# A change to a kernel

A Trainium2 kernel in raw Bass. Each change is traced through the code before it is run; then its result is given, and at the end why.

## The inputs

The reference program's inputs, by name, type and shape:

~~~text
x: float32 [8, 256, 256]
ctx_1024: float32 [8, 256, 256]
mask_Bx1x1xS2_ik0: int32 [8, 1, 1, 256]
L0_attn_w_qkv: float32 [256, 768]
L0_attn_w_out: float32 [256, 256]
L0_attn_bandha_gate: float32 [16, 8]
L0_xattn_Wq: float32 [256, 256]
L0_xattn_bq: float32 [256]
L0_xattn_Wk: float32 [256, 256]
L0_xattn_bk: float32 [256]
L0_xattn_Wv: float32 [256, 256]
L0_xattn_bv: float32 [256]
L0_xattn_Wo: float32 [256, 256]
L0_xattn_bo: float32 [256]
L0_ffn_Wr: float32 [256, 8]
L0_ffn_W1: float32 [8, 256, 1024]
L0_ffn_W2: float32 [8, 1024, 256]
~~~

## The kernel

This version passes the check below. Parts that the changes do not touch are left out, as marked.

~~~python
from contextlib import ExitStack
import concourse.bass as bass
from concourse import mybir
F32 = mybir.dt.float32
BF16 = mybir.dt.bfloat16
F16 = mybir.dt.float16
I32 = mybir.dt.int32
ALU = mybir.AluOpType
ACT = mybir.ActivationFunctionType
X = mybir.AxisListType.X
PMAX = bass.bass_isa.ReduceOp.max
P = 128
B, S, D = 8, 256, 256
H, HD = 16, 16
KT = D // P
TT = S // P
E, F = 8, 1024
FT = F // P
EPS = 1e-5
CAUSAL_FILL = -1e30
MASKED_SCORE = -1e9
# ... lines 22 to 27 stand in the diff
PAIRS = (BLOCKS - SINGLES) // 2
SPLIT = ALL_PAIRS - PAIRS
NTILE = PAIRS + SINGLES
COLUMNS = ALL_PAIRS + SINGLES
assert 2 * PAIRS + SINGLES == BLOCKS and SINGLES - E <= 2 * SPLIT
ROOM = B * S + TILE
# ... lines 34 to 38 left out
G = P // HD
# ... lines 40 to 71 left out
def wait(eng, sem, value):
    if value <= 0:
        return
    eng.wait_ge(sem, value)
class Steps:
    def __init__(self, eng, sem, per_batch, batch):
        self.eng, self.sem, self.count, self.end = eng, sem, batch * per_batch, per_batch
        self.n = 0
    def link(self, instruction):
        self.n += 1
        assert self.n <= self.end
        instruction.then_inc(self.sem, 1)
        wait(self.eng, self.sem, self.count + self.n)
    def done(self):
        assert self.n == self.end
class Router:
# ... lines 88 to 100 stand in the diff
        self.owner_f = sb("owner_f", [P, COLUMNS], F32)
        self.tile_scale = sb("tile_scale", [P, 2, COLUMNS], F32)
        self.odd = sb("odd", [P, E], F32)
        self.odd_rank = sb("odd_rank", [P, E], F32)
        self.odds = sb("odds", [P, 1], F32)
# ... lines 106 to 116 stand in the diff
        self.below = sb("below", [P, E, E], F32)
        self.rows = sb("rows", [P, B * S // TILE], F32)
        self.tile_no = sb("tile_no", [P, COLUMNS], F32)
        self.tiles = sb("tiles", [P, E], F32)
        self.first = sb("first", [P, E], F32)
        self.behind = sb("behind", [P, E], F32)
        self.rest = sb("rest", [P, E], I32)
        self.owner = sb("owner", [P, COLUMNS], I32)
# ... lines 125 to 133 stand in the diff
            return ctx.enter_context(nc.sbuf_tensor(f"{name}_{n}", shape, dt))
        self.name, self.cross = name, cross
        def sem(n):
            return ctx.enter_context(nc.semaphore(f"{name}_{n}"))
# ... lines 138 to 167 left out
        self.ln_done = sem("ln_done")
# ... lines 169 to 173 left out
        self.wts_in = sem("wts_in")
        self.wq_in = self.wts_in if cross else sem("wq_in")
        self.wk_in = self.wts_in if cross else sem("wk_in")
        self.wq = sb("wq", [P, KT, D], F32)
# ... lines 178 to 184 stand in the diff
        self.qf = sb("qf", [P, KT, S], F32)
        self.kf = sb("kf", [P, KT, S], F32)
        self.qp = sb("qp", [P, 3, KT, S], BF16)
        self.kp = sb("kp", [P, 3, KT, S], BF16)
# ... lines 189 to 191 left out
        self.mx = sb("mx", [P, TT if cross else TT + 1, H], F32)
# ... lines 193 to 198 left out
        self.an = sb("an", [P, TT, D], F32)
        self.aT = self.xT if cross else sb("aT", [P, KT, S], F32)
# ... lines 201 to 233 left out
        R = Router(nc, outer)
# ... lines 235 to 239 left out
def attention(nc, ctx, R, x, ctx_in, mask, w_q1, w_k1, w_v1, w_o1, gate_raw, wqT, bq, wkT, bk, wvT, bv,
              woT, bo, w_r, w_1, w_2):
    def sb(n, shape, dt):
        return ctx.enter_context(nc.sbuf_tensor(n, shape, dt))
    def sem(n):
        return ctx.enter_context(nc.semaphore(n))
    A = Stream(nc, ctx, R, "self", False)
    C = Stream(nc, ctx, R, "cross", True)
# ... lines 248 to 252 left out
    more = sb("more", [P, E, B * S // TILE], F32)
    before = sb("before", [P, E, E], F32)
    passed = sb("passed", [P, ALL_PAIRS, E], F32)
    skipped = sb("skipped", [P, ALL_PAIRS, E], F32)
    owner_f = R.owner_f
# ... lines 258 to 266 stand in the diff
    power = sb("power", [P, E * 2], F32)
    expert_no_i = sb("expert_no_i", [P, E], I32)
    x2, zeros, below = R.x2, R.zeros, R.below
# ... lines 270 to 277 left out
    rank = sb("rank", [P, TT, E], F32)
    chosen = sb("chosen", [P, TT, E], BF16)
    at = sb("at", [P, TT, E], F32)
# ... lines 281 to 287 stand in the diff
    pm = ctx.enter_context(nc.psum_tensor("pm", [P, 2, 512], F32))
    ps = ctx.enter_context(nc.psum_tensor("ps", [P, 2, 512], F32))
    pv = ctx.enter_context(nc.psum_tensor("pv", [P, 2, 512], F32))
    mrow_i = stage[0:B, 0:S].bitcast(I32)
    mrow = stage[0:B, S:2 * S]
    mres = stage[0:B, 2 * S:3 * S]
    mparts = stage[0:B, 3 * S:3 * S + 3 * S // 2].bitcast(BF16).rearrange("b (s t) -> b s t", s=3)
    mparts_d = nc.dram_tensor("mask_parts", (3, B, S), BF16, kind="Internal").ap()
# ... lines 296 to 305 left out
    mask_written = sem("mask_written")
# ... lines 307 to 320 left out
    gate_weights = sem("gate_weights")
    chosen_ready = sem("chosen_ready")
    places_full = sem("places_full")
# ... lines 324 to 329 stand in the diff
    logits_full = sem("logits_full")
    dve_setup = sem("dve_setup")
    block = ctx.enter_context(nc.Block())
    def schedule(iteration):
        for i in range(B + 2):
            iteration(i, i % 2)
    def has(i, shift):
        return 0 <= i + shift < B
    @block.sync
    def _(sp):
        def load_weights(T, wq, wk, wv, wo):
            for dst, src, loaded in ((raw[:, 2 * T.cross], wq, T.wq_in), (raw[:, 2 * T.cross + 1], wk, T.wk_in),
                                     (T.wv[:], wv, T.wts_in), (T.wo[:], wo, T.wts_in)):
                sp.dma_start(dst, src.rearrange("(k p) n -> p k n", p=P)).then_inc(loaded, 16)
        def load_bias(dst, src):
            for half in range(KT):
                with nc.allow_non_contiguous_dma(reason="once, 1 KB"):
                    sp.dma_start(dst[half * (P // KT):(half + 1) * (P // KT)],
                                 src[:, half].rearrange("(p k) -> p k", k=KT)).then_inc(C.wts_in, 16)
        def load_src(T, src, b, full):
            wait(sp, full, b)
            sp.dma_start(T.src, src[b].rearrange("(t p) d -> p t d", p=P)).then_inc(T.src_in, 16)
        def stack(T, b, par, split, parts, of, dst, stacked):
            wait(sp, split, b + 1)
            wait(sp, st_full, T.through(b - 2))
            for place, part in enumerate(of):
                rows = dst[HD * place:HD * (place + 1), par].rearrange("f (g k) t -> f g (k t)", g=G)
                sp.dma_start(rows, parts[:, part].rearrange("p k t -> p (k t)")).then_inc(stacked, 16)
# ... lines 358 to 369 left out
        sp.dma_start(A.src, x[0].rearrange("(t p) d -> p t d", p=P)).then_inc(A.src_in, 16)
# ... lines 371 to 375 left out
        load_bias(C.bq, bq)
        load_bias(C.bk, bk)
        sp.dma_start(C.bv[:], bv.partition_broadcast(P)).then_inc(C.wts_in, 16)
# ... lines 379 to 389 stand in the diff
                wait(sp, st_full, C.through(b - 2))
                if i == 1:
                    sp.wait_ge(const_ready, 2)
                    sp.wait_ge(mask_written, 16)
                rows = mparts_d[:, b, :].unsqueeze(1).to_broadcast((3, H, S))
                sp.dma_start(C.ks[STACK:STACK + MASK_ROWS, 1 - odd], rows).then_inc(mask_stacked, 16)
# ... lines 396 to 398 left out
            if has(i, -1):
                bring_q(C, i - 1, 1 - odd)
            if i == 0:
                sp.wait_ge(dve_setup, 1)
                sp.dma_start(mparts_d.rearrange("s b t -> b s t"), mparts[:]).then_inc(mask_written, 16)
                bring_q(A, 1, 1)
            if has(i, 0):
                stack_max(A, i, odd)
                load_context(i)
            if has(i, 1):
                if i > 0:
                    bring_q(A, i + 1, 1 - odd)
                bring_k(A, i + 1, 1 - odd)
            if has(i, -1):
                stack_max(C, i - 1, 1 - odd)
            if i == B:
                sp.wait_ge(rest_ready, 1)
# ... lines 416 to 422 stand in the diff
        sp.wait_ge(placed, 5)
        expert = sp.value_load(R.owner[0:1, 0:1], min_val=0, max_val=E - 1)
        sp.dma_start(R.raw1[:, 0].rearrange("p (k n) -> p k n", k=KT),
                     w_1[bass.ds(expert, 1)].rearrange("o (k p) n -> p (o k) n", p=P)).then_inc(R.w1_in[0], 16)
        sp.wait_ge(mask_written, 16 * 2)
    @block.gpsimd
    def _(pool):
        setup = Steps(pool, pool_setup, 100, 0)
        setup.link(pool.memset(identf[:], 0.0))
        setup.link(pool.affine_select(out=identf[:], in_=identf[:], compare_op=ALU.not_equal, fill=1.0, base=0,
                                      pattern=[[-1, P]], channel_multiplier=1))
# ... lines 434 to 436 left out
        setup.link(pool.affine_select(out=identb[:], in_=identb[:], compare_op=ALU.not_equal, fill=1.0, base=0,
                                      pattern=[[-1, P]], channel_multiplier=1))
        setup.link(pool.affine_select(out=tri_qk[:], in_=tri_qk[:], compare_op=ALU.is_ge, fill=CAUSAL_FILL,
                                      base=0, pattern=[[-1, P]], channel_multiplier=1))
        setup.link(pool.affine_select(out=tri_kq[:], in_=tri_kq[:], compare_op=ALU.is_ge, fill=CAUSAL_FILL,
                                      base=0, pattern=[[1, P]], channel_multiplier=-1))
        setup.link(pool.memset(zeros[:], 0.0))
        setup.link(pool.memset(R.run[:], 0.0))
        setup.link(pool.memset(below[:], 1.0))
        setup.link(pool.affine_select(out=below[:], in_=below[:], compare_op=ALU.is_gt, fill=0.0, base=0,
                                      pattern=[[1, E], [-1, E]], channel_multiplier=0))
        setup.link(pool.memset(all_ones[:], 1.0))
        setup.link(pool.affine_select(out=upper[:], in_=all_ones[:], compare_op=ALU.is_gt, fill=0.0, base=0,
                                      pattern=[[1, P]], channel_multiplier=-1))
        setup.link(pool.iota(rows_i[:], pattern=[[TILE, B * S // TILE]], base=P, channel_multiplier=0))
# ... lines 452 to 460 stand in the diff
        setup.link(pool.tensor_copy(R.room[:], R.room_i[:]))
        pool.drain().then_inc(const_ready, 1)
        pool.wait_ge(A.src_in, 16)
        pool.tensor_copy(A.res[:], A.src).then_inc(A.res_copied, 1)
# ... lines 465 to 469 left out
        def split_q(T, b):
# ... lines 471 to 474 left out
            c.link(pool.tensor_tensor(T.qf[:], T.qf[:], T.qp[:, 0], ALU.subtract))
            c.link(pool.tensor_copy(T.qp[:, 1], T.qf[:]))
            c.done()
            pool.tensor_tensor(T.qp[:, 2], T.qf[:], T.qp[:, 1], ALU.subtract).then_inc(T.q_split, 1)
        def split_k(T, b):
# ... lines 480 to 483 left out
            c.link(pool.tensor_tensor(T.kf[:], T.kf[:], T.keep.unsqueeze(1).to_broadcast((P, KT, S)), ALU.mult))
            c.link(pool.tensor_copy(T.kp[:, 0], T.kf[:]))
            c.link(pool.tensor_tensor(T.kf[:], T.kf[:], T.kp[:, 0], ALU.subtract))
            c.link(pool.tensor_copy(T.kp[:, 1], T.kf[:]))
            c.done()
            pool.tensor_tensor(T.kp[:, 2], T.kf[:], T.kp[:, 1], ALU.subtract).then_inc(T.k_split, 1)
        pool.wait_ge(C.wts_in, 16 * 11)
        def iteration(i, odd):
            if has(i, -1):
                split_k(C, i - 1)
            if has(i, 0) and i > 0:
# ... lines 495 to 508 stand in the diff
                wait(pool, A.ln_done, i)
                wait(pool, C.res_done, i - 1)
                pool.tensor_tensor(C.res[:], A.out[:], C.bo[:].unsqueeze(1).to_broadcast((P, TT, D)), ALU.add)\
                    .then_inc(C.res_copied, 1)
            if i == B:
# ... lines 514 to 526 stand in the diff
        pe.wait_ge(ident_ready, 1)
        def transpose(T, src, dst_full):
            for k in range(KT):
                for t in range(TT):
                    o = (k * TT + t) * P
                    last = pe.transpose(T.pp[:, o:o + P], src[:, t, k * P:(k + 1) * P], identf[:])
# ... lines 533 to 539 left out
        def values(T, b, before, count):
            wait(pe, before, count)
            for t in range(TT):
                o = T.pp[:, t * D:(t + 1) * D]
# ... lines 544 to 616 left out
        def transpose_weighted(T, b, half, before, count):
            wait(pe, pv_evac, 2 * T.order(b) + half + 1)
            wait(pe, before, count)
# ... lines 620 to 643 left out
        def places(b):
# ... lines 645 to 648 left out
            rows = chosen[:].rearrange("p t e -> p (t e)")
# ... lines 650 to 704 left out
        def iteration(i, odd):
            for s in range(H + LAG):
# ... lines 707 to 722 left out
                if has(i, -1):
# ... lines 724 to 729 left out
                    if s == C_TOKENS_T:
                        wait(pe, A.ln_done, b + 1)
# ... lines 732 to 736 left out
            for s in range(H + LAG):
# ... lines 738 to 756 left out
                if has(i, -2) and s == X2_T:
                    wait(pe, C.ln_done, i - 1)
# ... lines 759 to 766 left out
        pe.wait_ge(max_read, C.through(B - 1))
        fill(pm[:, 0, 0:P], FILL_END)
    @block.scalar
    def _(act):
# ... lines 771 to 776 left out
        def copy(dst, src, full, b, evac):
            wait(act, full, b + 1)
            act.copy(dst, src).then_inc(evac, 1)
# ... lines 780 to 809 left out
        def evac_weighted(T, b, half):
            wait(act, pv_full, T.head(b, 8 * (half + 1)))
            wait(act, T.weights_full, 2 * b - 1 + half)
# ... lines 813 to 831 left out
        for at_place, part in enumerate(K_PARTS):
            rows = A.ks[HD * at_place:HD * (at_place + 1), 0].rearrange("f (g k) t -> f g (k t)", g=G)
            act.dma_start(rows, A.kp[:, part].rearrange("p k t -> p (k t)")).then_inc(A.k_stacked, 16)
# ... lines 835 to 837 left out
        act.activation(C.bq[:], C.bq[:], ACT.Copy, scale=D ** -0.5).then_inc(placed, 1)
# ... lines 839 to 847 left out
        def load_matrix(e, m):
# ... lines 849 to 851 left out
            src = (w_1, w_2)[m][bass.ds(e, 1)]
            dst = stage.rearrange("p (k n) -> p k n", k=(KT, FT)[m])
            act.dma_start(dst, src.rearrange("o (k p) n -> p (o k) n", p=P)).then_inc(stage_in, 16)
# ... lines 855 to 859 left out
        def iteration(i, odd):
            for s in range(H + LAG):
# ... lines 862 to 875 left out
                if has(i, 0) and s == (MOVE if i > 0 else 7):
                    if i == 0:
                        act.wait_ge(dve_setup, 1)
                        act.wait_ge(mask_written, 16)
# ... lines 880 to 911 left out
    def _(dve):
        setup = Steps(dve, dve_chain, 100, 0)
# ... lines 914 to 929 left out
        def split_k(T, b):
# ... lines 931 to 938 left out
            dve.tensor_tensor(T.kp[:, 2], T.kf[:], T.kp[:, 1], ALU.subtract).then_inc(T.k_split, 1)
# ... lines 940 to 947 left out
        def split_max(T, b):
# ... lines 949 to 958 left out
            dve.tensor_tensor(T.np[:, :, 2], T.nr[:], T.np[:, :, 1], ALU.subtract).then_inc(T.nm_split, 1)
        def normalise(T, b, half):
            wait(dve, T.weights_full, 2 * b + half + 1)
# ... lines 962 to 969 left out
        def split_q(T, b):
# ... lines 971 to 973 left out
            dve.tensor_tensor(T.qp[:, 2], T.qf[:], T.qp[:, 1], ALU.subtract).then_inc(T.q_split, 1)
        def split_first(T):
# ... lines 976 to 980 left out
            dve.tensor_tensor(T.qp[:, 2], T.qf[:], T.qp[:, 1], ALU.subtract).then_inc(T.q_split, 1)
# ... lines 982 to 988 left out
        def residual(T, b):
            wait(dve, T.o_full, b + 1)
            wait(dve, T.res_copied, b + 1)
            wait(dve, T.ln_done, b)
# ... lines 993 to 1001 left out
        def layernorm(T, b, readers):
# ... lines 1003 to 1017 left out
            last.then_inc(T.ln_done, 1)
# ... lines 1019 to 1032 left out
        def route(b, step):
# ... lines 1034 to 1042 left out
            if step == 1:
# ... lines 1044 to 1050 left out
                c.link(dve.tensor_tensor(eq[:], other, own, ALU.is_equal))
                c.link(dve.tensor_tensor(eq[:], eq[:], below[:].unsqueeze(1).to_broadcast((P, TT, E, E)), ALU.mult))
            if step == 2:
                c.link(dve.tensor_tensor(gt[:], gt[:], eq[:], ALU.add))
                c.link(dve.tensor_reduce(rank[:], gt[:], X, ALU.add))
                wait(dve, places_full, b)
                dve.tensor_scalar(chosen[:], rank[:], float(TOP), None, ALU.is_lt).then_inc(chosen_ready, 1)
                for k in range(TOP):
                    last = dve.tensor_scalar(R.pick[:, k, bass.ds(b * TT, TT)], rank[:], float(k), None, ALU.is_equal)
                c.link(last)
            if step == 3:
                wait(dve, places_full, b + 1)
                place = rank[:]
                c.link(dve.tensor_tensor(place, C.pp[:, 0:TT * E].rearrange("p (t e) -> p t e", e=E),
                                         R.run[:].unsqueeze(1).to_broadcast((P, TT, E)), ALU.add))
                dve.tensor_tensor(R.run[:], R.run[:], C.pp[:, TT * E:(TT + 1) * E], ALU.add).then_inc(places_read, 1)
                c.link(dve.tensor_tensor(at[:], place, R.room[:].unsqueeze(1).to_broadcast((P, TT, E)), ALU.add))
            if step == 4:
                wait(dve, places_read, b + 1)
                for k in range(TOP):
                    last = dve.tensor_tensor(pw[:, k], R.pick[:, k, bass.ds(b * TT, TT)], at[:], ALU.mult)
# ... lines 1072 to 1078 stand in the diff
            if step == 5:
                for k in range(TOP):
                    last = dve.tensor_tensor(pw[:, k], R.pick[:, k, bass.ds(b * TT, TT)], g[:], ALU.mult)
                c.link(last)
                c.link(dve.tensor_reduce(R.wk[:, :, bass.ds(b * TT, TT)], pw[:], X, ALU.add))
                c.done()
        def measure(e, m, s):
            n = 2 * e + m
            if s == H:
                wait(dve, stage_in, 16 * (n + 1))
                dve.tensor_reduce(largest[:, n:n + 1], stage, X, ALU.max, apply_absolute_value=True)\
                   .then_inc(largest_ready, 1)
        def end(T, b, s, readers):
            if s == WEIGHTED[T.cross]:
                normalise(T, b, 0)
            if s == WEIGHTED[T.cross] + 1:
                normalise(T, b, 1)
            if s == OUT[T.cross]:
                residual(T, b)
            if s == NORM[T.cross]:
# ... lines 1099 to 1158 left out
        dve.wait_ge(places_read, B)
        def over(table, shape):
            return table.to_broadcast(shape)
        setup.link(dve.tensor_tensor(more[:], over(R.run[:].unsqueeze(2), (P, E, B * S // TILE)),
                                 over(R.rows[:].unsqueeze(1), (P, E, B * S // TILE)), ALU.is_gt))
        setup.link(dve.tensor_reduce(R.tiles[:], more[:], X, ALU.add))
        setup.link(dve.tensor_tensor(before[:], over(R.tiles[:].unsqueeze(1), (P, E, E)), R.below[:], ALU.mult))
        setup.link(dve.tensor_reduce(R.first[:], before[:], X, ALU.add))
        setup.link(dve.tensor_tensor(R.behind[:], R.first[:], R.tiles[:], ALU.add))
        paired = slice(0, ALL_PAIRS)
        setup.link(dve.tensor_tensor(passed[:], over(R.behind[:].unsqueeze(1), (P, ALL_PAIRS, E)),
                                 over(R.tile_no[:, paired].unsqueeze(2), (P, ALL_PAIRS, E)), ALU.is_le))
        setup.link(dve.tensor_reduce(owner_f[:, paired], passed[:], X, ALU.add))
        dve.tensor_scalar(R.owner[:, paired], owner_f[:, paired], float(E - 1), None, ALU.min).then_inc(owner_ready, 1)
        setup.link(dve.tensor_tensor(skipped[:], passed[:], over(R.tiles[:].unsqueeze(1), (P, ALL_PAIRS, E)), ALU.mult))
        setup.link(dve.tensor_reduce(start[:], skipped[:], X, ALU.add))
        setup.link(dve.tensor_tensor(start[:], R.tile_no[:, paired], start[:], ALU.subtract))
        setup.link(dve.tensor_scalar(some[:], owner_f[:, paired], float(E), float(TILE), ALU.is_lt, ALU.mult))
        setup.link(dve.tensor_tensor(start[:], start[:], some[:], ALU.mult))
        setup.link(dve.scalar_tensor_tensor(source_f[:], owner_f[:, paired], float(ROOM), start[:], ALU.mult, ALU.add))
        dve.tensor_copy(R.source[:, paired], source_f[:])
        setup.link(dve.tensor_scalar(owner_f[:, paired], owner_f[:, paired], float(E - 1), None, ALU.min))
        setup.link(dve.tensor_tensor(passed[:], over(owner_f[:, paired].unsqueeze(2), (P, ALL_PAIRS, E)),
                                 over(R.expert_no[:].unsqueeze(1), (P, ALL_PAIRS, E)), ALU.is_equal))
        for m in range(2):
            setup.link(dve.tensor_tensor(skipped[:], passed[:],
# ... lines 1185 to 1190 stand in the diff
    def sem(n):
        return ctx.enter_context(nc.semaphore(n))
    XT = TILE // P
    SPREAD = 6
    GROUP = 4
    identf = sb("ident2", [P, P], F32)
    tile_no, first, behind, owner, source, rest = R.tile_no, R.first, R.behind, R.owner, R.source, R.rest
    gs = sb("gs2", [P, NT], F32)
    pw = sb("pw2", [P, TOP, NT, E], F32)
    wk = R.wk
# ... lines 1201 to 1219 stand in the diff
    w1 = sb("w1", [P, 2, 2, KT, F], F16)
    w2 = sb("w2", [P, 3, 2, FT, D], F16)
    unscale = sb("unscale2", [P, E], F32)
    factor = sb("factor", [P, TOP, NT], F32)
    xT = sb("xTt", [P, 2, 2, KT, TILE], F16)
    hid = sb("hid", [P, 2, 2, FT, TILE], F16)
    yt = sb("yt", [P, 2, XT, D], F32)
    yg = sb("yg", [P, NT, TOP, D], F32)
    y = sb("y", [P, NT, D], F32)
    st = sb("fst", [P, NT, 6], F32)
    mv = sb("fmv", [P, NT, 2], F32)
    ve = sb("fve", [P, NT], F32)
    lnv = sb("flnv", [P, NT], F32)
    y0 = sb("fy0", [P, NT], F32)
    yy = sb("fyy", [P, NT], F32)
    rstd = sb("frstd", [P, NT], F32)
    ph = ctx.enter_context(nc.psum_tensor("ph", [P, 4, 512], F32))
    py = ctx.enter_context(nc.psum_tensor("py", [P, 2, 512], F32))
    pt = ctx.enter_context(nc.psum_tensor("pt", [P, 512], F32))
    tables = sem("tables")
# ... lines 1240 to 1247 stand in the diff
    w1_low = sem("w1_low")
    w2_high = sem("w2_high")
    w2_low = sem("w2_low")
# ... lines 1251 to 1259 left out
    gathered = [sem(f"gathered{s}") for s in range(NT // GROUP)]
# ... lines 1261 to 1272 left out
    def column(j):
        if j < 3 * SPREAD:
            return j // 3 * 2 + j % 3 if j % 3 < 2 else ALL_PAIRS + j // 3
        j -= 3 * SPREAD
        return 2 * SPREAD + j if j < PAIRS - 2 * SPREAD else ALL_PAIRS + SPREAD + j - (PAIRS - 2 * SPREAD)
    def blocks(j):
        return XT if column(j) < PAIRS else 1
    def stored_blocks(j):
        return sum(blocks(i) for i in range(j % 2, j + 1, 2))
    @block.sync
    def _(sp):
        def load_w1(j):
            wait(sp, w1_low, j - 1)
            expert = sp.value_load(owner[0:1, bass.ds(column(j), 1)], min_val=0, max_val=E - 1)
            sp.dma_start(raw1[:, j % 2].rearrange("p (k n) -> p k n", k=KT),
                         w_1[bass.ds(expert, 1)].rearrange("o (k p) n -> p (o k) n", p=P))\
              .then_inc(w1_in[j % 2], 16)
        def load_w2(j):
            if j >= 2:
                low_w2_done(sp, j - 2)
            expert = sp.value_load(owner[0:1, bass.ds(column(j), 1)], min_val=0, max_val=E - 1)
            sp.dma_start(raw2[:, j % 2].rearrange("p (k n) -> p k n", k=FT),
                         w_2[bass.ds(expert, 1)].rearrange("o (k p) n -> p (o k) n", p=P))\
# ... lines 1296 to 1330 stand in the diff
            count = sp.value_load(stores[0:1, u:u + 1], min_val=16 * SPREAD, max_val=16 * stored_blocks(NTILE - 2 + u))
            sp.wait_ge(y_stored[u], count)
            sp.sem_inc(R.home_ticks)
        for s in range(NT // GROUP):
            for k in range(TOP):
                rows = R.home_d[k * B * S + s * GROUP * P:k * B * S + (s + 1) * GROUP * P]
                sp.dma_start(yg[:, s * GROUP:(s + 1) * GROUP, k], rows.rearrange("(t p) d -> p t d", p=P))\
                  .then_inc(gathered[s], 16)
        for s in range(NT // GROUP):
# ... lines 1340 to 1342 left out
        for u in range(2):
            sp.wait_ge(y_stored[u], 16 * stored_blocks(NTILE - 2 + u))
        sp.wait_ge(stored, 16 * NT // GROUP)
    @block.gpsimd
    def _(pool):
        c = Steps(pool, tables, 100, 0)
        c.link(pool.memset(identf[:], 0.0))
        c.link(pool.affine_select(out=identf[:], in_=identf[:], compare_op=ALU.not_equal, fill=1.0, base=0,
                                  pattern=[[-1, P]], channel_multiplier=1))
        c.link(pool.memset(weight[:], 16.0))
        pairs = weight[:, 0:3 * SPREAD].rearrange("p (n k) -> p n k", k=3)[:, :, 0:2]
# ... lines 1354 to 1367 stand in the diff
        schedule(step)
    @block.tensor
    def _(pe):
        nothing = R.zeros[:].bitcast(BF16)
# ... lines 1372 to 1374 left out
        def transpose(j, u, i):
            pe.wait_ge(x_in[u], 16 * (i + 1))
            wait(pe, xT_evac, j)
            for k in range(KT):
                for t in range(blocks(j)):
                    o = (k * XT + t) * P
                    last = pe.transpose(pt[:, o:o + P], xin[:, u, t, k * P:(k + 1) * P], identf[:])
            last.then_inc(t_done, 1)
        def hidden(j, u, i):
            n_rows = blocks(j) * P
# ... lines 1385 to 1407 left out
        def step(j, u, i):
# ... lines 1409 to 1416 left out
    def _(act):
        def high_w1(j):
            wait(act, w1_in[j % 2], 16 * (j // 2 + 1))
            wait(act, h_full, 4 * (j - 1))
            act.activation(w1[:, j % 2, 0].rearrange("p k n -> p (k n)"), raw1[:, j % 2], ACT.Identity,
                           scale=scale[:, 0, column(j):column(j) + 1]).then_inc(w1_high, 1)
        def high_w2(j):
            wait(act, w2_in[j % 2], 16 * (j // 2 + 1))
            wait(act, m2_done, j - 2)
            act.activation(w2[:, j % 3, 0].rearrange("p k n -> p (k n)"), raw2[:, j % 2], ACT.Identity,
                           scale=scale[:, 1, column(j):column(j) + 1]).then_inc(w2_high, 1)
        def step(j, u, i):
# ... lines 1429 to 1448 left out
        schedule(step)
# ... lines 1450 to 1454 left out
        for s in range(NT // GROUP):
            sl = slice(s * GROUP, (s + 1) * GROUP)
# ... lines 1457 to 1462 left out
        normalise(NT // GROUP - 1)
    @block.vector
    def _(dve):
        c = Steps(dve, dve_chain, 200, 0)
# ... lines 1467 to 1499 stand in the diff
            for m in range(2):
                c.link(dve.tensor_tensor(matched[:, :, 0:E], match[:, :, 0:E],
                                             over(R.scale[:, :, m].unsqueeze(1), (P, SINGLES, E)), ALU.mult))
                c.link(dve.tensor_reduce(R.tile_scale[:, m, alone], matched[:, :, 0:E], X, ALU.add))
            dve.drain().then_inc(lone_scaled, 1)
        def used_tiles():
            dve.wait_ge(tables_ready, 1)
            c.link(dve.tensor_scalar(lone[:], behind[:, E - 1:E], -float(PAIRS), 0.0, ALU.add, ALU.max))
            c.link(dve.scalar_tensor_tensor(lone[:], lone[:], 2.0, R.odds[:], ALU.mult, ALU.add))
            spread = used[:, 0:3 * SPREAD].rearrange("p (n k) -> p n k", k=3)
            pairs, singles = 2 * SPREAD, 3 * SPREAD + PAIRS - 2 * SPREAD
            c.link(dve.tensor_scalar(spread[:, :, 0:2], tile_no[:, 0:pairs].rearrange("p (n k) -> p n k", k=2),
                                     behind[:, E - 1:E], None, ALU.is_lt))
            c.link(dve.tensor_scalar(spread[:, :, 2], tile_no[:, 0:SPREAD], lone[:, 0:1], None, ALU.is_lt))
            c.link(dve.tensor_scalar(used[:, 3 * SPREAD:singles], tile_no[:, pairs:PAIRS], behind[:, E - 1:E], None,
                                     ALU.is_lt))
            c.link(dve.tensor_scalar(used[:, singles:NTILE], tile_no[:, SPREAD:SINGLES], lone[:, 0:1], None, ALU.is_lt))
            c.link(dve.tensor_tensor(used[:], used[:], tile_no[:, 0:NTILE], ALU.mult))
            c.link(dve.tensor_reduce(ends[:], used[:], X, ALU.max))
            c.link(dve.tensor_scalar(used[:], tile_no[:, 0:NTILE], ends[:, 0:1], None, ALU.is_le))
# ... lines 1520 to 1535 left out
        def evac_x(j, u):
            dve.wait_ge(t_done, j + 1)
            wait(dve, h_full, 4 * (j - 1))
            rows = slice(0, blocks(j) * P)
            tile = pt[:].rearrange("p (k t) -> p k t", k=KT)[:, :, rows]
            dve.tensor_scalar(xT[:, u, 0, :, rows], tile, X_SCALE, None, ALU.mult).then_inc(x_high, 1)
# ... lines 1542 to 1544 left out
        def low_hidden(j, u):
            for f in range(FT // 2):
                dve.wait_ge(relu_done, 4 * j + f + 1)
                rows = slice(0, blocks(j) * P)
                dve.scalar_tensor_tensor(hid[:, u, 1, 2 * f:2 * f + 2, rows],
                                         ph[:, f].rearrange("p (f t) -> p f t", f=2)[:, :, rows],
                                         0.0, hid[:, u, 0, 2 * f:2 * f + 2, rows], ALU.max, ALU.subtract)\
                   .then_inc(low_done, 1)
        def evac_y(j, u, i):
# ... lines 1554 to 1556 left out
            dve.tensor_copy(yt[:, u, 0:blocks(j)], py[:, u].rearrange("p (t d) -> p t d", t=XT)[:, 0:blocks(j)]).then_inc(y_evac, 1)
        def low_w1(j):
            wait(dve, w1_high, j + 2)
            dve.scalar_tensor_tensor(w1[:, j % 2, 1].rearrange("p k n -> p (k n)"), raw1[:, j % 2],
                                     scale[:, 0, column(j):column(j) + 1], w1[:, j % 2, 0].rearrange("p k n -> p (k n)"),
                                     ALU.mult, ALU.subtract).then_inc(w1_low, 1)
        def low_w2(j):
            wait(dve, w2_high, j + 1)
            dve.scalar_tensor_tensor(w2[:, j % 3, 1].rearrange("p k n -> p (k n)"), raw2[:, j % 2],
                                     scale[:, 1, column(j):column(j) + 1], w2[:, j % 3, 0].rearrange("p k n -> p (k n)"),
                                     ALU.mult, ALU.subtract).then_inc(w2_low, 1)
        for k in range(KT):
            dve.wait_ge(w1_high, k + 1)
# ... lines 1570 to 1576 stand in the diff
                evac_x(j + 1, 1 - u)
            if j == 0:
                low_w1(1)
                single_scales()
# ... lines 1581 to 1583 left out
            if j + 2 < NTILE:
# ... lines 1585 to 1587 left out
            if j + 1 < NTILE:
# ... lines 1589 to 1591 left out
        schedule(step)
        evac_y(NTILE - 1, (NTILE - 1) % 2, (NTILE - 1) // 2)
        def finish(s):
            sl = slice(s * GROUP, (s + 1) * GROUP)
# ... lines 1596 to 1602 left out
        for s in range(NT // GROUP):
            sl = slice(s * GROUP, (s + 1) * GROUP)
            dve.wait_ge(gathered[s], 16 * TOP)
# ... lines 1606 to 1654 left out
~~~

## The check

Each version is built for the chip and then run in the instruction-level simulator with its race detector on. The run must end, and the outputs must be finite and agree with the reference within bounds. A version can fail by a data race, a semaphore race, a deadlock, NaN or inf, wrong values, a read of memory that it has not written, or a refusal by the build. The simulator fills memory that was never written with NaN and refuses most reads of bytes that still belong to an earlier tile.

## Change 1, to the kernel above

~~~diff
--- before.py
+++ after.py
@@ -22,6 +22,7 @@
 TOP = 2
 NT = B * TT
 TILE = 256
+ROW = 272
 BLOCKS = B * S * TOP // P + E - 1
 ALL_PAIRS = BLOCKS // 2
 SINGLES = E + 1
@@ -88,13 +89,16 @@
     def __init__(self, nc, ctx):
         def sb(n, shape, dt):
             return ctx.enter_context(nc.sbuf_tensor(n, shape, dt))
-        self.homes = sb("homes", [P, TOP, NT], I32)
+        self.homes_i = sb("homes_i", [P, TOP, NT], I32)
+        self.homes = sb("homes", [P, TOP, NT], F32)
+        self.nowhere = sb("nowhere", [P, 1], I32)
+        self.single_f = sb("single_f", [P, 2, SINGLES], F32)
         self.slot = sb("slot", [P, TOP, TT], I32)
         self.x2 = sb("x2", [P, NT, D], F32)
         self.pick = sb("pick", [P, TOP, NT, E], F32)
         self.wk = sb("wk", [P, TOP, NT], F32)
         self.run = sb("run", [P, E], F32)
-        self.zeros = sb("zeros", [P, D], F32)
+        self.zeros = sb("zeros", [P, ROW], F32)
         self.unscale = sb("unscale", [P, E, 2], F32)
         self.scale = sb("scale", [P, E, 2], F32)
         self.expert_no = sb("expert_no", [P, E], F32)
@@ -106,11 +110,10 @@
         def sem(n):
             return ctx.enter_context(nc.semaphore(n))
         self.raw1 = sb("raw1", [P, 2, KT * F], F32)
-        self.xin = sb("xin", [P, 2, TILE // P, D], F32)
+        self.xin = sb("xin", [P, 2, TILE // P, ROW], F32)
         self.w1_in = [sem("w1_in0"), sem("w1_in1")]
         self.x_in = [sem("x_in0"), sem("x_in1")]
         self.scattered = sem("scattered")
-        self.named = sem("named")
         self.slot_ready = sem("slot_ready")
         self.home_ticks = sem("home_ticks")
         self.source_f = sb("source_f", [P, ALL_PAIRS], F32)
@@ -125,9 +128,8 @@
         self.source = sb("source", [P, COLUMNS], I32)
         self.room_i = sb("room_i", [P, E], I32)
         self.room = sb("room", [P, E], F32)
-        self.home_d = nc.dram_tensor("home_y", (TOP * B * S + E * ROOM + TILE, D), F32, kind="Internal").ap()
-        self.name_d = nc.dram_tensor("home_of_row", (E * ROOM + TILE, 1), I32, kind="Internal").ap()
-        self.xs_d = nc.dram_tensor("sorted_x", (E * ROOM + TILE, D), F32, kind="Internal").ap()
+        self.home_d = nc.dram_tensor("home_y", (TOP * B * S + NTILE * TILE, D), F32, kind="Internal").ap()
+        self.xs_d = nc.dram_tensor("sorted_x", (E * ROOM + TILE, ROW), F32, kind="Internal").ap()
 class Stream:
     def __init__(self, nc, ctx, R, name, cross):
         def sb(n, shape, dt):
@@ -178,7 +180,7 @@
         self.wk = sb("wk", [P, KT, D], F32)
         self.wv = sb("wv", [P, KT, D], F32)
         self.wo = sb("wo", [P, KT, D], F32)
-        self.src = R.xin[:, cross]
+        self.src = R.xin[:, cross, :, 0:D]
         self.xT = sb("xT", [P, KT, S], F32)
         self.cT = sb("cT", [P, KT, S], F32) if cross else self.xT
         self.res = sb("res", [P, TT, D], F32)
@@ -258,9 +260,13 @@
     start = sb("start", [P, ALL_PAIRS], F32)
     some = sb("some", [P, ALL_PAIRS], F32)
     source_f = R.source_f
+    key_owner = sb("key_owner", [P, 2 * E], F32)
+    key_source = sb("key_source", [P, 2 * E], F32)
+    key = sb("key", [P, 2 * E], F32)
     rows_i = sb("rows_i", [P, B * S // TILE], I32)
     tile_no_i = sb("tile_no_i", [P, COLUMNS], I32)
     stage = R.raw1[:, 0]
+    named = R.raw1[:, 1, 0:TOP * TT * ROW].rearrange("p (k t d) -> p k t d", k=TOP, t=TT)
     raw = R.raw1[:, 1].rearrange("p (m k n) -> p m k n", m=4, k=KT)
     largest = sb("largest", [P, E * 2], F32)
     largest_all = sb("largest_all", [P, E * 2], F32)
@@ -281,7 +287,6 @@
     pw = sb("pw", [P, TOP, TT, E], F32)
     slot_f = sb("slot_f", [P, TOP, TT], F32)
     slot = R.slot
-    unnamed = sb("unnamed", [P, (E * ROOM + TILE) // P], I32)
     wr = sb("wr", [P, KT, E], F32)
     x2T = sb("x2T", [P, KT, S], F32)
     p = sb("p", [P, 2 * FOUR, 2 * S], F32)
@@ -324,6 +329,7 @@
     places_read = sem("places_read")
     rest_ready = sem("rest_ready")
     cleared = sem("cleared")
+    carried = sem("carried")
     owner_ready = sem("owner_ready")
     slot_ready = R.slot_ready
     scattered = R.scattered
@@ -379,11 +385,9 @@
         sp.dma_start(C.bo[:], bo.partition_broadcast(P)).then_inc(C.wts_in, 16)
         bring_q(A, 0, 0)
         def iteration(i, odd):
-            if i == 1:
-                sp.dma_start(R.name_d.rearrange("(p n) o -> p (n o)", p=P), unnamed[:]).then_inc(cleared, 16)
             if i == B:
                 sp.dma_start(R.xs_d[E * ROOM:E * ROOM + TILE].rearrange("(n p) d -> p n d", p=P),
-                             zeros[:].unsqueeze(1).to_broadcast((P, TILE // P, D))).then_inc(mask_written, 16)
+                             zeros[:].unsqueeze(1).to_broadcast((P, TILE // P, ROW))).then_inc(mask_written, 16)
             if has(i, -1):
                 b = i - 1
                 bring_k(C, b, 1 - odd)
@@ -416,7 +420,7 @@
                 for e in range(E):
                     row = sp.value_load(R.rest[0:1, e:e + 1], min_val=0, max_val=E * ROOM - P - S)
                     sp.dma_start(R.xs_d[bass.ds(row, P + S)].rearrange("(n p) d -> p n d", p=P),
-                                 R.zeros[:].unsqueeze(1).to_broadcast((P, (P + S) // P, D))).then_inc(cleared, 16)
+                                 R.zeros[:].unsqueeze(1).to_broadcast((P, (P + S) // P, ROW))).then_inc(cleared, 16)
         schedule(iteration)
         sp.wait_ge(owner_ready, 1)
         sp.wait_ge(largest_ready, 2 * E)
@@ -452,9 +456,10 @@
         setup.link(pool.tensor_copy(R.rows[:], rows_i[:]))
         setup.link(pool.iota(tile_no_i[:], pattern=[[1, COLUMNS]], base=0, channel_multiplier=0))
         setup.link(pool.tensor_copy(R.tile_no[:], tile_no_i[:]))
-        setup.link(pool.iota(R.homes[:], pattern=[[B * S, TOP], [P, NT]], base=0, channel_multiplier=1))
-        setup.link(pool.iota(unnamed[:], pattern=[[1, (E * ROOM + TILE) // P]], base=TOP * B * S,
-                             channel_multiplier=(E * ROOM + TILE) // P))
+        setup.link(pool.iota(R.homes_i[:], pattern=[[B * S, TOP], [P, NT]], base=0, channel_multiplier=1))
+        setup.link(pool.tensor_copy(R.homes[:], R.homes_i[:]))
+        setup.link(pool.iota(R.nowhere[:], pattern=[[1, 1]], base=TOP * B * S, channel_multiplier=1))
+        setup.link(pool.tensor_copy(zeros[:, D:D + 1], R.nowhere[:]))
         setup.link(pool.iota(expert_no_i[:], pattern=[[1, E]], base=0, channel_multiplier=0))
         setup.link(pool.tensor_copy(R.expert_no[:], expert_no_i[:]))
         setup.link(pool.iota(R.room_i[:], pattern=[[ROOM, E]], base=0, channel_multiplier=0))
@@ -495,14 +500,6 @@
                 wait(pool, A.src_in, 16 * (i + 1))
                 wait(pool, A.res_done, i)
                 pool.tensor_copy(A.res[:], A.src).then_inc(A.res_copied, 1)
-            if has(i, -3):
-                if i == 3:
-                    pool.wait_ge(cleared, 16)
-                for k in range(TOP):
-                    for t in range(TT):
-                        pool.indirect_dma_start(R.name_d, bass.IndirectOffsetOnAxis(ap=slot[:, k, t:t + 1], axis=0),
-                                                R.homes[:, k, (i - 3) * TT + t:(i - 3) * TT + t + 1], None)\
-                            .then_inc(R.named, 16)
             if has(i, 1):
                 split_q(A, i + 1)
             if has(i, -1):
@@ -514,13 +511,22 @@
                 pool.wait_ge(largest_ready, 2 * E)
                 pool.partition_all_reduce(largest_all[:], largest[:], P, PMAX).then_inc(largest_all_ready, 1)
             if has(i, -2):
+                tokens = slice((i - 2) * TT, (i - 1) * TT)
+                wait(pool, C.ln_done, i - 1)
+                wait(pool, scattered, 16 * TOP * TT * (i - 2))
+                pool.tensor_copy(named[:, :, :, D], R.homes[:, :, tokens])
+                for k in range(TOP):
+                    last = pool.tensor_copy(named[:, k, :, 0:D], x2[:, tokens])
+                last.then_inc(carried, 1)
                 wait(pool, slot_ready, i - 1)
+                wait(pool, carried, i - 1)
                 if i - 2 == B - 1:
-                    pool.wait_ge(cleared, 16 * (E + 1))
+                    pool.wait_ge(cleared, 16 * E)
                 for k in range(TOP):
                     for t in range(TT):
-                        pool.indirect_dma_start(R.xs_d, bass.IndirectOffsetOnAxis(ap=slot[:, k, t:t + 1], axis=0),
-                                                x2[:, (i - 2) * TT + t], None).then_inc(scattered, 16)
+                        pool.indirect_dma_start(R.xs_d,
+                                                bass.IndirectOffsetOnAxis(ap=slot[:, k, t:t + 1], axis=0),
+                                                named[:, k, t], None).then_inc(scattered, 16)
         schedule(iteration)
     @block.tensor
     def _(pe):
@@ -1072,7 +1078,6 @@
                 c.link(last)
                 c.link(dve.tensor_reduce(slot_f[:], pw[:], X, ALU.add))
                 wait(dve, scattered, 16 * TOP * TT * b)
-                wait(dve, R.named, 16 * TOP * TT * b)
                 dve.tensor_copy(slot[:], slot_f[:]).then_inc(slot_ready, 1)
             if step == 4 and b == B - 2:
                 dve.tensor_tensor(R.rest[:], R.run[:], R.room[:], ALU.add).then_inc(rest_ready, 1)
@@ -1185,6 +1190,34 @@
                                      over(R.scale[:, :, m].unsqueeze(1), (P, ALL_PAIRS, E)), ALU.mult))
             setup.link(dve.tensor_reduce(R.tile_scale[:, m, paired], skipped[:], X, ALU.add))
         route(B - 1, 5)
+        match, matched = (t[:].rearrange("p n e -> p (n e)")[:, 0:SINGLES * 2 * E].rearrange("p (n e) -> p n e", n=SINGLES)
+                          for t in (passed, skipped))
+        setup.link(dve.scalar_tensor_tensor(more[:], over(R.rows[:].unsqueeze(1), (P, E, B * S // TILE)), -float(P),
+                                            over(R.run[:].unsqueeze(2), (P, E, B * S // TILE)), ALU.add, ALU.is_lt))
+        setup.link(dve.tensor_reduce(R.odd[:], more[:], X, ALU.add))
+        setup.link(dve.tensor_tensor(R.odd[:], R.odd[:], R.tiles[:], ALU.subtract))
+        dve.tensor_reduce(R.odds[:], R.odd[:], X, ALU.add)
+        setup.link(dve.tensor_tensor(before[:], over(R.odd[:].unsqueeze(1), (P, E, E)), R.below[:], ALU.mult))
+        dve.tensor_reduce(R.odd_rank[:], before[:], X, ALU.add)
+        setup.link(dve.tensor_scalar(key[:, 0:E], R.odd[:], -1.0, float(COLUMNS), ALU.add, ALU.mult))
+        dve.tensor_tensor(key[:, 0:E], key[:, 0:E], R.odd_rank[:], ALU.add)
+        dve.tensor_scalar(key[:, E:2 * E], R.tile_no[:, 0:E], R.odds[:, 0:1], None, ALU.add)
+        dve.tensor_copy(key_owner[:, 0:E], R.expert_no[:])
+        last_pairs = slice(PAIRS, ALL_PAIRS)
+        for half in range(2):
+            split = bass.ds(E + half, SPLIT, step=2)
+            dve.tensor_copy(key_owner[:, split], R.owner_f[:, last_pairs])
+            dve.tensor_scalar(key_source[:, split], R.source_f[:, last_pairs], float(half * P - E * ROOM), None, ALU.add)
+        setup.link(dve.scalar_tensor_tensor(key_source[:, 0:E], R.tiles[:], float(TILE), R.room[:], ALU.mult, ALU.add))
+        setup.link(dve.tensor_scalar(key_source[:, 0:E], key_source[:, 0:E], -float(E * ROOM), None, ALU.add))
+        setup.link(dve.tensor_tensor(match, over(key[:].unsqueeze(1), (P, SINGLES, 2 * E)),
+                                 over(R.tile_no[:, 0:SINGLES].unsqueeze(2), (P, SINGLES, 2 * E)), ALU.is_equal))
+        for n, table in enumerate((key_owner, key_source)):
+            setup.link(dve.tensor_tensor(matched, match, over(table[:].unsqueeze(1), (P, SINGLES, 2 * E)),
+                                         ALU.mult))
+            setup.link(dve.tensor_reduce(R.single_f[:, n], matched, X, ALU.add))
+        dve.tensor_copy(R.owner[:, slice(ALL_PAIRS, COLUMNS)], R.single_f[:, 0])
+        dve.tensor_scalar(R.source[:, slice(ALL_PAIRS, COLUMNS)], R.single_f[:, 1], float(E * ROOM), None, ALU.add)
 def experts(nc, ctx, R, w_1, w_2, out):
     def sb(n, shape, dt):
         return ctx.enter_context(nc.sbuf_tensor(n, shape, dt))
@@ -1201,19 +1234,17 @@
     used = sb("used", [P, NTILE], F32)
     lone = sb("lone", [P, 1], F32)
     ends = sb("ends", [P, 1], F32)
-    more = sb("more2", [P, E, B * S // TILE], F32)
-    before = sb("before2", [P, E, E], F32)
-    key = sb("key", [P, 2 * E], F32)
-    key_source = sb("key_source", [P, 2 * E], F32)
-    key_owner = sb("key_owner", [P, 2 * E], F32)
     match = sb("match", [P, SINGLES, 2 * E], F32)
     matched = sb("matched", [P, SINGLES, 2 * E], F32)
-    single_f = sb("single_f", [P, 2, SINGLES], F32)
+    single_f = R.single_f
     stores_f = sb("stores_f", [P, 2], F32)
     stores = sb("stores", [P, 2], I32)
     nmr = sb("nmr", [P, NT], F32)
     weight = sb("weight", [P, NTILE], F32)
     home = sb("home", [P, NTILE, XT], I32)
+    apart_i = sb("apart_i", [P, NTILE, XT], I32)
+    apart = sb("apart", [P, NTILE, XT], F32)
+    away = sb("away", [P, XT], F32)
     raw1, xin, scale = R.raw1, R.xin, R.tile_scale
     w1_in, x_in = R.w1_in, R.x_in
     raw2 = sb("raw2", [P, 2, FT * D], F32)
@@ -1240,8 +1271,7 @@
     tables_ready = sem("tables_ready")
     dve_chain = sem("dve_chain2")
     stores_ready = sem("stores_ready")
-    home_in = [sem("home_in0"), sem("home_in1")]
-    lone_ready = sem("lone_ready")
+    home_read = sem("home_read")
     lone_scaled = sem("lone_scaled")
     w2_in = [sem("w2_in0"), sem("w2_in1")]
     w1_high = sem("w1_high")
@@ -1296,35 +1326,23 @@
               .then_inc(w2_in[j % 2], 16)
         def load_x(j, u):
             wait(sp, t_done, j - 1)
+            wait(sp, home_read, j - 1)
             row = sp.value_load(source[0:1, bass.ds(column(j), 1)], min_val=0, max_val=E * ROOM + (XT - blocks(j)) * P)
-            sp.dma_start(xin[:, u, 0:blocks(j)], R.xs_d[bass.ds(row, blocks(j) * P)].rearrange("(t p) d -> p t d", p=P))\
+            sp.dma_start(xin[:, u, 0:blocks(j)],
+                         R.xs_d[bass.ds(row, blocks(j) * P)].rearrange("(t p) d -> p t d", p=P))\
               .then_inc(x_in[u], 16)
-        def load_home(j, u):
-            wait(sp, home_in[u], 16 * (j // 2))
-            row = sp.value_load(source[0:1, bass.ds(column(j), 1)], min_val=0, max_val=E * ROOM + (XT - blocks(j)) * P)
-            with nc.allow_non_contiguous_dma(reason="1 KB"):
-                sp.dma_start(home[:, j, 0:blocks(j)],
-                             R.name_d[bass.ds(row, blocks(j) * P)].rearrange("(t p) o -> p (t o)", p=P))\
-                  .then_inc(home_in[u], 16)
         sp.wait_ge(R.scattered, 16 * TOP * TT * B)
         load_x(0, 0)
         load_x(1, 1)
         load_w1(1)
         load_w2(0)
         def step(j, u, i):
-            if j == 0:
-                sp.wait_ge(lone_ready, 1)
             if j + 2 < NTILE:
                 load_w1(j + 2)
             if j + 1 < NTILE:
                 load_w2(j + 1)
             if j + 2 < NTILE:
                 load_x(j + 2, u)
-            if j == 1:
-                sp.wait_ge(R.named, 16 * TOP * TT * B)
-                load_home(0, 0)
-            if j > 0:
-                load_home(j, u)
         schedule(step)
         sp.wait_ge(stores_ready, 1)
         for u in range(2):
@@ -1354,14 +1372,22 @@
         c.link(pool.memset(pairs, 16.0 * XT))
         c.link(pool.memset(weight[:, 3 * SPREAD:3 * SPREAD + PAIRS - 2 * SPREAD], 16.0 * XT))
         pool.drain().then_inc(tables_ready, 1)
-        for k in range(TOP):
-            for t in range(TT):
-                pool.indirect_dma_start(R.name_d, bass.IndirectOffsetOnAxis(ap=R.slot[:, k, t:t + 1], axis=0),
-                                        R.homes[:, k, (B - 1) * TT + t:(B - 1) * TT + t + 1], None)\
-                    .then_inc(R.named, 16)
+        c.link(pool.iota(apart_i[:], pattern=[[TILE, NTILE], [P, XT]], base=0, channel_multiplier=0))
+        c.link(pool.tensor_copy(apart[:], apart_i[:]))
+        def take_homes(j):
+            pool.wait_ge(x_in[j % 2], 16 * (j // 2 + 1))
+            name, mine = xin[:, j % 2, 0:blocks(j), D], apart[:, j, 0:blocks(j)]
+            c.link(pool.tensor_scalar(away[:, 0:blocks(j)], name, float(TOP * B * S), None, ALU.is_ge))
+            c.link(pool.tensor_tensor(away[:, 0:blocks(j)], away[:, 0:blocks(j)], mine, ALU.mult))
+            c.link(pool.tensor_tensor(away[:, 0:blocks(j)], name, away[:, 0:blocks(j)], ALU.add))
+            pool.tensor_copy(home[:, j, 0:blocks(j)], away[:, 0:blocks(j)]).then_inc(home_read, 1)
+        for j in range(2):
+            take_homes(j)
         def step(j, u, i):
+            if j + 2 < NTILE:
+                take_homes(j + 2)
             pool.wait_ge(y_evac, j + 1)
-            pool.wait_ge(home_in[u], 16 * (j // 2 + 1))
+            pool.wait_ge(home_read, j + 1)
             for t in range(blocks(j)):
                 pool.indirect_dma_start(R.home_d, bass.IndirectOffsetOnAxis(ap=home[:, j, t:t + 1], axis=0),
                                         yt[:, u, t], None).then_inc(y_stored[u], 16)
@@ -1467,33 +1493,6 @@
         def over(table, shape):
             return table.to_broadcast(shape)
         alone = slice(ALL_PAIRS, COLUMNS)
-        def single_tiles():
-            c.link(dve.scalar_tensor_tensor(more[:], over(R.rows[:].unsqueeze(1), (P, E, B * S // TILE)), -float(P),
-                                                over(R.run[:].unsqueeze(2), (P, E, B * S // TILE)), ALU.add, ALU.is_lt))
-            c.link(dve.tensor_reduce(R.odd[:], more[:], X, ALU.add))
-            c.link(dve.tensor_tensor(R.odd[:], R.odd[:], R.tiles[:], ALU.subtract))
-            dve.tensor_reduce(R.odds[:], R.odd[:], X, ALU.add)
-            c.link(dve.tensor_tensor(before[:], over(R.odd[:].unsqueeze(1), (P, E, E)), R.below[:], ALU.mult))
-            dve.tensor_reduce(R.odd_rank[:], before[:], X, ALU.add)
-            c.link(dve.tensor_scalar(key[:, 0:E], R.odd[:], -1.0, float(COLUMNS), ALU.add, ALU.mult))
-            dve.tensor_tensor(key[:, 0:E], key[:, 0:E], R.odd_rank[:], ALU.add)
-            dve.tensor_scalar(key[:, E:2 * E], R.tile_no[:, 0:E], R.odds[:, 0:1], None, ALU.add)
-            dve.tensor_copy(key_owner[:, 0:E], R.expert_no[:])
-            last_pairs = slice(PAIRS, ALL_PAIRS)
-            for half in range(2):
-                split = bass.ds(E + half, SPLIT, step=2)
-                dve.tensor_copy(key_owner[:, split], R.owner_f[:, last_pairs])
-                dve.tensor_scalar(key_source[:, split], R.source_f[:, last_pairs], float(half * P - E * ROOM), None, ALU.add)
-            c.link(dve.scalar_tensor_tensor(key_source[:, 0:E], R.tiles[:], float(TILE), R.room[:], ALU.mult, ALU.add))
-            c.link(dve.tensor_scalar(key_source[:, 0:E], key_source[:, 0:E], -float(E * ROOM), None, ALU.add))
-            c.link(dve.tensor_tensor(match[:], over(key[:].unsqueeze(1), (P, SINGLES, 2 * E)),
-                                     over(R.tile_no[:, 0:SINGLES].unsqueeze(2), (P, SINGLES, 2 * E)), ALU.is_equal))
-            for n, table in enumerate((key_owner, key_source)):
-                c.link(dve.tensor_tensor(matched[:], match[:], over(table[:].unsqueeze(1), (P, SINGLES, 2 * E)),
-                                             ALU.mult))
-                c.link(dve.tensor_reduce(single_f[:, n], matched[:], X, ALU.add))
-            dve.tensor_copy(R.owner[:, alone], single_f[:, 0])
-            dve.tensor_scalar(R.source[:, alone], single_f[:, 1], float(E * ROOM), None, ALU.add).then_inc(lone_ready, 1)
         def single_scales():
             c.link(dve.tensor_tensor(match[:, :, 0:E], over(single_f[:, 0].unsqueeze(2), (P, SINGLES, E)),
                                          over(R.expert_no[:].unsqueeze(1), (P, SINGLES, E)), ALU.is_equal))
@@ -1570,7 +1569,6 @@
             last = dve.scalar_tensor_tensor(w1[:, 0, 1, k], raw1[:, 0, k * F:(k + 1) * F], scale[:, 0, 0:1],
                                             w1[:, 0, 0, k], ALU.mult, ALU.subtract)
         last.then_inc(w1_low, 1)
-        single_tiles()
         evac_x(0, 0)
         def step(j, u, i):
             if not (j == NTILE - 1):
~~~

### Trace

1. Inventory, in diff order.
- `ROW = 272`.
- Router: `homes_i`, F32 `homes`, `nowhere`, `single_f`; `zeros` and `xin` widened to ROW. `named` semaphore and `name_d` gone; `home_d` has 4096 + NTILE*TILE rows; `xs_d` rows hold 272 floats.
- Stream: `src` becomes a 0:D slice of `xin`.
- attention: `key*` tables, `named` view on `raw1[:, 1]`, `unnamed` gone, `carried` added.
- sp: name clearing removed, zero DMAs widened.
- pool setup: homes converted, `zeros[:, D]` set to 4096+p.
- pool iteration: name scatter removed, `named` filled and scattered, `cleared` target 16*E.
- dve: the wait on `R.named` removed; `single_tiles` moved to the end of attention.
- experts: `apart`, `away`, `home_read`; `load_home`, `home_in`, `lone_ready` removed; `take_homes` added on pool.

2. Constants: BLOCKS = 32+7 = 39, ALL_PAIRS 19, SINGLES 9, PAIRS 15, SPLIT 4, NTILE 24, COLUMNS 28. The `named` view needs 2*2*272 = 1088 of 2048 floats, so it fits. `match` needs 9*16 = 144 of the 19*8 = 152 floats of `passed`, and also fits. Space: Router grows 128+4+72+64+256 = 524 B; attention adds 192 and drops 146*4 = 584; experts drops 776 and adds 392. Net growth, by these raw sizes, is about 140 B at most. The total cannot be formed from the printed lines.

3. Does `named` overwrite live data? `raw1[:, 1]` holds the four raw projection matrices. Pool first writes `named` at i=2, after `wait(pool, C.ln_done, 1)`. Batch 0 of the cross stream needs both streams' q and k, so the raw weights have been used by then. The exact raw readers are in left-out lines. At the far end, `load_w1(1)` writes the same half, but sp first does `sp.wait_ge(R.scattered, 16 * TOP * TT * B)`. Both ends are ordered.

4. Are columns 257..271 of `named` ever written? No pool copy writes them. The loop in `load_weights` fills `raw[:, 0..3]`, all 2048 floats, so these bytes hold finite old weights. `zeros` is memset over all ROW. Thus every byte of an `xs_d` row that is later loaded was written, and the padding is never computed on: transposes read only `k*P:(k+1)*P`, and the name is column D.

5. Reuse of `named`. i=2: the scattered wait is 0; copies, `carried` 1, four DMAs. i=3: waits scattered 64. i=9: waits 64*7 = 448, then cleared 128. `wait(pool, carried, i - 1)` stands before the DMAs. Only the last of three copies increments, but each Q7 core works its own partitions in order, and completion needs all eight cores. The earlier copies are therefore done too. Shapes: `named[:, :, :, D]` is [P,2,2], equal to `R.homes[:, :, tokens]`; `named[:, k, :, 0:D]` equals `x2[:, tokens]`. x2 is complete at `C.ln_done`, the same condition PE uses for it.

6. `cleared`: the name DMA's 16 is gone and eight row DMAs remain, giving 128 = 16*E. This matches. The semaphore has no other printed incrementer.

7. Pad rows. A pair tile exists only if run > 256i+128, and an odd single takes at most 128 rows, so pads number at most 127, all in the last block. Clearing covers 384 rows from `rest`, and the last batch adds at most 256 per expert: 256+127 < 384. Names repeat modulo 128, so at most 127 consecutive pads have distinct names. Unused tiles read `E*ROOM` rows, whose names are 4096+p per block. `apart` adds 256j+128t, so no home exceeds 4096+23*256+128+127 = 10239, inside 4096+6144 = 10240 rows. Real names are at most 4095, so `is_ge` 4096 separates them. F32 holds all of these exactly.

8. The `xin` slots. `load_x(j)` waits t_done j-1 and home_read j-1, meaning tiles 0..j-2 are both transposed and named. j=2: both must be 1. j=23: both 22. `take_homes` reads the name in linked steps before the increment. `x_in[j % 2]` reaches 16*(j//2+1), and the next load cannot be issued before both readers finish, so no foreign increment can meet the wait.

9. `away` is rewritten by the next `take_homes` while the previous `tensor_copy` has no wait of its own. Is that a race? The new writer is behind it on pool, and each core serves the same partitions of both, finishing its share first. The stated hazard concerns partitions of a different core, absent here. The Trainium skill does not say how a checker treats this pair, but the data order holds.

10. Can pool deadlock? At step j pool waits x_in for tile j+2 before storing j. At j=0 that needs sp past `load_w1(2)` (w1_low 1), `load_w2(1)` and t_done 1, none needing a store of tile 0. Middle, j=10: pool has stored 0..9. DVE runs evac_y one step late, as the trailing `evac_y(NTILE - 1, ...)` suggests, and evac_y(11) would be the first to need store 9, which is done. Loading tile 12 needs transpose 10 and w1_low 11, both before evac_y(12). At j=22 and 23 no take occurs. No cycle appears.

11. Link limits. Pool tables: 5 + 2 + 3*24 = 79, within 100. DVE setup: 19 printed at the end plus 12 moved, leaving 69 for the left-out beginning, ample.

12. Moved `single_tiles`. `more`, `before`, `passed` and `skipped` have linked last readers before being overwritten. `R.tiles`, `R.run`, `R.room`, `R.source_f` and `owner_f` keep the values used formerly. `key`'s unlinked writes precede linked `key_source` instructions, so they are complete before `match`. The last two writes, `R.owner` and `R.source` for singles, carry no increment, while sp reads column 19 at step 0 after `lone_ready` has gone. The end of attention's `nc.Block()` separates them. PE likewise ends that block with an unlinked `fill`, which proves nothing for reads. The code of the block end is not shown; this is the chief residual risk.

13. `zeros` now has a nonzero column D, and `nothing` becomes 544 bf16 wide, with nonzeros at 512 onward. Its uses are in left-out lines; a slice below 512 is unaffected, a whole-width use would not be. The sp DMAs broadcast to ROW consistently, after const_ready 2. `A.src` as a strided 3-D view is legal in the printed transpose, copy and DMA.

14. Weighing: names, counts, slots and pads all agree. The riskiest new access is the rewriting of `xin` under pool's name read, closed by `wait(sp, home_read, j - 1)`. What remains open is the block boundary after the unlinked table writes and the hidden uses of `nothing`; neither is shown failing. The forecast is a pass.

Verdict before the run: it passes the check (chance of passing: 75 in 100).

### Result

The version failed with a data race.

~~~text
RaceCondition: Single-core race (core 0)
WRITE(away) without proper synchronization with prior op READ(away) which is Pool instruction #188, but this WRITE is only synchronized with Pool instructions through #187.
Prior Instruction I-9670 :  PL TensorCopy wait:S[tables]>=10 out=[dt.int32@home_set:[[48, 128], [1, 2]]] in=[dt.float32@away_set:[[2, 128], [1, 2]]]  update:S[home_read]++1
Current Instruction I-9672 :  PL TensorScalarPtr wait:S[x_in1]>=16 out=[dt.float32@away_set:[[2, 128], [1, 2]]] in=[dt.float32@xin_set+800:[[1088, 128], [272, 2]], 4096] op0=AluOpType.is_ge reverse0=False op1=AluOpType.bypass reverse1=False apply_transpose=False is_tensor_scalar_addr=False is_scalar_tensor_tensor=False is_tensor_tensor_scan=False negate_second_output=False  update:S[tables]++1
~~~

## Trying a fix

Step 9 saw this pair but dismissed it. I-9670 is the `tensor_copy` of `take_homes(0)`: it reads `away` after `tables` reached 10 and increments `home_read`. I-9672 is the `is_ge` of `take_homes(1)`: it writes `away` after only `x_in1` reached 16. That wait, in `pool.wait_ge(x_in[j % 2], 16 * (j // 2 + 1))`, proves Pool instructions only through #187, and the read is #188. The added `take_homes`, with one shared `away`, set this off. The repair must make each call wait for the earlier copy; its entry serves every `j`. A similar unwaited end stands after `single_tiles` moved: the last `R.source` write has no link before the block ends, although sp reads it later. Linking it covers the `R.owner` write before it too.

~~~diff
--- before.py
+++ after.py
@@ -1218,5 +1218,6 @@
             setup.link(dve.tensor_reduce(R.single_f[:, n], matched, X, ALU.add))
         dve.tensor_copy(R.owner[:, slice(ALL_PAIRS, COLUMNS)], R.single_f[:, 0])
-        dve.tensor_scalar(R.source[:, slice(ALL_PAIRS, COLUMNS)], R.single_f[:, 1], float(E * ROOM), None, ALU.add)
+        setup.link(dve.tensor_scalar(R.source[:, slice(ALL_PAIRS, COLUMNS)], R.single_f[:, 1], float(E * ROOM), None,
+                                     ALU.add))
 def experts(nc, ctx, R, w_1, w_2, out):
     def sb(n, shape, dt):
@@ -1376,4 +1377,5 @@
         c.link(pool.tensor_copy(apart[:], apart_i[:]))
         def take_homes(j):
+            wait(pool, home_read, j)
             pool.wait_ge(x_in[j % 2], 16 * (j // 2 + 1))
             name, mine = xin[:, j % 2, 0:blocks(j), D], apart[:, j, 0:blocks(j)]
~~~

Before call `j`, exactly `j` copies have been issued, so `home_read` at `j` proves the last reader of `away` finished; at 0 the helper emits nothing. The wait depends only on earlier Pool work, so it adds no cycle. The DVE link takes one more of its 100 counts and no space. Risks are faults later in the expert phase that this stop hid, such as the block boundary, left-out uses of `zeros`, or the store order. Chance of passing: 80 in 100.

The patched version passed the check.

The run bears out the wait on `home_read`; the patched version was not run on a chip. It is real order between copy and overwrite, more than the same-core accesses need. The try's "That wait" is wrong: in the reported call, for tile 1, the `x_in` wait proves nothing of the Pool work in `take_homes`, since `load_x(1, 1)` waits for no `home_read`; `tables>=10` on the copy gives #187. The `R.source` link guards an unprinted block end, and its need is unproven.

## Why change 1 failed

Rule, from the message: Pool program order alone does not order this write after that read; the checker asks for a wait that shows the reader complete. Before the change there was no `away`: `load_home` filled `home` by DMA, and Pool waited on `home_in` before using it.

On a chip no harm follows. Both instructions cover `away` on 128 partitions, so each Q7 core reads and writes the same 16 partitions, and the Trainium skill's GPSIMD page says a core starts the next instruction as soon as it finishes its share of the last. Its stale-data warning concerns a different core's partitions. Only the checker objects.

The trace in hindsight. Step 9 went wrong. It found exactly this pair, asking about `away` being "rewritten by the next `take_homes`" while the `tensor_copy` "has no wait of its own", then closed it because "the data order holds". That argument concerns the cores; the check asks for a completed semaphore wait. The printed code showed the gap: the loop `for j in range(2)`, which makes the reported pair, has no wait on `home_read` between its calls, and in `step` the call `take_homes(j + 2)` stands before `pool.wait_ge(home_read, j + 1)`. The sp wait in `load_x`, `wait(sp, home_read, j - 1)`, covers copies only through tile j-2, never the immediately preceding one. Setup code that links even consecutive Pool memsets pointed the same way.

Step 14 then left the pair out of its remaining risks. Of the two it kept, the widened `nothing` stands unchanged in the patched version, which passed. The unlinked `R.owner` and `R.source` writes were given a link there, so the run does not show whether the block boundary alone would have ordered them. The link counts recount correctly, and so does the home arithmetic as an upper bound.

To carry over. When a Pool helper reuses one scratch tile on every call, check that a wait orders the next call's first write to the tile after its last reader has completed, as a wait on the semaphore that the reader increments does. Same-core order may protect the chip, but it did not satisfy this race detector.
